# A change to a kernel

A Trainium2 kernel in raw Bass. Each change is traced through the code before it is run; then its result is given, and at the end why.

## The inputs

From the reference program:

~~~python
kernel_name = 'mk_cond_resid_d2_seqx_r4_e79b26'
~~~

The reference program's inputs, by name, type and shape:

~~~text
x: float32 [2, 1024, 256]
cond_1024: float32 [2, 256]
L0_cond_W_in: float32 [256, 256]
L0_cond_b_in: float32 [256]
L0_cond_Wih0: float32 [768, 256]
L0_cond_Whh0: float32 [768, 256]
L0_cond_bih0: float32 [768]
L0_cond_bhh0: float32 [768]
L0_cond_Wih1: float32 [768, 256]
L0_cond_Whh1: float32 [768, 256]
L0_cond_bih1: float32 [768]
L0_cond_bhh1: float32 [768]
L0_cond_W_out: float32 [256, 256]
L0_cond_b_out: float32 [256]
L0_cond_W_gate: float32 [256, 256]
L0_cond_b_gate: float32 [256]
L1_cond_router_W: float32 [512, 8]
L1_cond_router_bias: float32 [8]
L1_cond_w1: float32 [256, 512]
L1_cond_w3: float32 [256, 512]
L1_cond_w2: float32 [512, 256]
L1_cond_W1e: float32 [8, 256, 256]
L1_cond_W2e: float32 [8, 256, 256]
~~~

## The kernel

This version passes the check below.

~~~python
from contextlib import ExitStack
import concourse.bass as bass
from concourse import mybir
from concourse.alu_op_type import AluOpType as ALU
ACT = mybir.ActivationFunctionType
AX = mybir.AxisListType
F32 = mybir.dt.float32
P = 128
B, T, D = 2, 1024, 256
KT = D // P
NQ = 4
U = D // NQ
UB = U // 32
NGATE = 4
CH = 16
ROWS = CH * B
BODY = 8 * CH
LAG = CH + 4
ELT = 4
ROW = 2 + UB * ELT
STEP = B * ROW
HS, E, HE = 512, 8, 256
TB = 512
TG = BODY * B
MLAG = BODY + LAG + 5
SH = HS // P
UNITS = [("s", i) for i in range(SH)] + [("e", i) for i in range(E)]
TSTEP = 2 * BODY
HALF = TSTEP // 2
def places_biases(t):
    return CH <= t < T - CH
R, A = 0, 1
def r_first(l, j):
    return (j + LAG * l) % 8 != 6
def projection_pieces(l):
    return {8: (R, None), 10: (A, 0), 12: (A, 1)} if l == 0 else {1: (R, None), 2: (A, 0), 3: (A, 1)}
def mixing_pieces():
    free = [s for s in range(1, BODY) if s % CH > 3]
    pieces = [(i, q, kt) for i in range(KT, KT * B * T // TB) for q in range(2) for kt in range(KT)]
    return dict(zip(free, pieces))
class Mixture:
    def __init__(self):
        self.ops = {k: [] for k in ("pe", "act", "dve")}
        self.when, self.value, self.engine = {}, {}, {}
    def transfer(self, name, after, took):
        self.when[name], self.engine[name], self.value[name] = self.when[after] + took, "spread", 32
        assert self.half(name) == self.half(after)
    def add(self, engine, name, waits, issue, beside=False, even=False):
        last = self.ops[engine][-1][0] if self.ops[engine] else -1
        gap = lambda w: 2 if engine == "pe" and self.engine[w] != "pe" else 0 if engine != "pe" and self.engine[w] == "pe" else 1
        h = max([self.when[w] + gap(w) for w in waits] + [last + (0 if beside else 1)])
        while self.busy(engine, h) or even and h % 2:
            h += 1
        assert h < TSTEP, (name, h)
        done_before = [n for n, e in self.engine.items() if e == engine and self.when[n] // HALF == h // HALF]
        self.when[name], self.engine[name], self.value[name] = h, engine, len(done_before) + 1
        self.ops[engine].append((h, name, waits, issue))
    def busy(self, engine, h):
        j, part = (h // 2 + MLAG) % CH, h % 2
        if engine == "pe":
            return part == 1 or j in projection_pieces(1)
        if engine == "act":
            return ((j - LAG) if part else j) % CH in (1, 2)
        return (j, part) in ((13, 0), (3, 1))
    def half(self, name):
        return self.when[name] // HALF
    def total(self, engine, half):
        return sum(1 for n, e in self.engine.items() if e == engine and self.half(n) == half)
    def past_half(self, engine, half):
        mine = [o for o in self.ops[engine] if o[0] // HALF == half]
        late = [k for k, o in enumerate(mine) if any(self.half(w) != half for w in o[2])]
        if late or half == 0:
            k = max(late, default=0)
            return half, k + 1, mine[k][0]
        before = [o for o in self.ops[engine] if o[0] // HALF == half - 1]
        return half - 1, len(before), before[-1][0]
    def past_slot(self, half):
        return max(max(self.past_half(k, half)[2] for k in self.ops), half * HALF) // 2
def gru_moe_kernel(nc, a, out):
    with ExitStack() as ctx:
        def sb(name, *shape):
            return ctx.enter_context(nc.sbuf_tensor(name, list(shape), F32))
        def sem(name):
            return ctx.enter_context(nc.semaphore(name))
        w_in = sb("w_in", P, KT, D)
        w_x = [sb(f"w_x{l}", P, KT, NQ, 3 * U) for l in range(2)]
        w_h = [sb(f"w_h{l}", P, KT, NQ, 3 * U) for l in range(2)]
        biases = [sb(f"biases{l}", P, NGATE * U) for l in range(2)]
        w_out = sb("w_out", P, KT, D)
        w_gate = sb("w_gate", P, KT, D)
        w_r = sb("w_r", P, 2 * KT, E)
        w_1 = sb("w_1", P, KT, HS)
        w_3 = sb("w_3", P, KT, HS)
        w_2 = sb("w_2", P, SH, D)
        w_1e = sb("w_1e", P, E, KT, HE)
        w_2e = sb("w_2e", P, E, KT, D)
        b_in = sb("b_in", P, KT)
        b_out = sb("b_out", P, KT)
        b_gate = sb("b_gate", P, KT)
        b_r = sb("b_r", E, 1)
        cond = sb("cond", P, KT, B)
        ones = sb("ones", P, ROWS)
        x_t = sb("x_t", P, KT, T * B)
        mixed = sb("mixed", P, KT, T * B + ROWS)
        hist = sb("hist", P, KT, ROWS + T * B)
        w_b = [hist[:, 0, l * NQ * NGATE * U:(l + 1) * NQ * NGATE * U].rearrange("p (q u) -> p q u", q=NQ) for l in range(2)]
        in_bias = sb("in_bias", P, KT, B)
        gate_th = sb("gate_th", P, KT, B)
        gate1 = sb("gate1", P, KT, B)
        b_gate_half = sb("b_gate_half", P, KT)
        r_bias = sb("r_bias", E, B)
        stage = [sb(f"stage{l}", P, KT, ROWS) for l in range(2)]
        cells = [sb(f"cells{l}", P, CH * STEP) for l in range(2)]
        factors = [sb(f"factors{l}", P, STEP) for l in range(2)]
        n_first = [sb(f"n_first{l}", P, ROWS, UB, 3) for l in range(2)]
        r_pre = [sb(f"r_pre{l}", P, ROWS, UB) for l in range(2)]
        z_pre = [sb(f"z_pre{l}", P, ROWS, UB) for l in range(2)]
        n_second = [[sb(f"n_second{l}_{p}", P, ROWS, UB, 3) for p in range(2)] for l in range(2)]
        x2 = sb("x2", P, KT, TG)
        y = sb("y", P, KT, TG)
        NB = TG // 32
        score_th = sb("score_th", E, TG)
        scores = sb("scores", 32, 2, TG)
        by_tok = sb("by_tok", 32, 2, NB, 32)
        order = sb("order", 32, E)
        top = sb("top", 32, NB)
        rest = sb("rest", 32, NB, E)
        equal = sb("equal", 32, NB, E)
        lead = sb("lead", 32, NB)
        mask = sb("mask", 32, NB, E)
        sel = sb("sel", 32, NB, E)
        denom = sb("denom", 32, NB)
        big = sb("big", 32, NB)
        recip = sb("recip", 32, NB)
        tie = sb("tie", 32, NB)
        comb = sb("comb", 32, NB, 32)
        comb_t = sb("comb_t", P, TG)
        c_all = sb("c_all", P, E, TG)
        act_t = [sb(f"act_t{i}", P, KT, TG) for i in range(2)]
        mid = sb("mid", P, 2, TG)
        hid = [sb(f"hid{i}", P, KT, TG) for i in range(2)]
        weights = nc.dram_tensor("weights", (E, TG), F32, kind="Internal").ap()
        banks = [ctx.enter_context(nc.psum_tensor(f"bank{i}", [P, 512], F32)) for i in range(8)]
        r_sums = [[banks[l][:, p * U:(p + 1) * U] for p in range(2)] for l in range(2)]
        sums = [[banks[2 + l][:, p * NGATE * U:(p + 1) * NGATE * U] for p in range(2)] for l in range(2)]
        acc = banks[4][:, :].rearrange("p (m n) -> p m n", m=KT)
        ups = [banks[5 + i][:, :].rearrange("p (m n) -> p m n", n=TG) for i in range(2)]
        n_scan = [banks[7][:, 3 * B * UB * l:3 * B * UB * (l + 1)] for l in range(2)]
        s_ld = sem("s_ld")
        s_xld = [sem(f"s_xld{i}") for i in range(B * T // TB)]
        s_bld = sem("s_bld")
        s_wld = [sem(f"s_wld{l}") for l in range(2)]
        s_mld = sem("s_mld")
        s_set = sem("s_set")
        s_bias = sem("s_bias")
        s_zero = sem("s_zero")
        s_mps = sem("s_mps")
        s_cps = sem("s_cps")
        s_mix = sem("s_mix")
        s_gate = sem("s_gate")
        s_stg = sem("s_stg")
        s_bps = sem("s_bps")
        s_bsb = sem("s_bsb")
        s_x0 = sem("s_x0")
        s_hist = sem("s_hist")
        KINDS = ("r", "pe", "turn", "for_n", "n", "for_h", "h", "pool", "bias", "x", "xn", "go")
        sets = [[{k: sem(f"s_{k}{l}_{p}") for k in KINDS} for p in range(2)] for l in range(2)]
        m_sets = [{k: sem(f"m_{k}_{p}") for k in ("pe", "dve", "act", "spread", "out", "go")} for p in range(2)]
        def numbers(semaphores):
            nums = [s.num for s in semaphores.values()]
            assert nums == list(range(nums[0], nums[0] + len(nums)))
            return range(nums[0], nums[0] + len(nums))
        first_loads = [(w_in, "w_in"), (b_in, "b_in"), (cond, "cond"), (w_gate, "w_gate"), (b_gate, "b_gate"), (w_r, "w_r")]
        gru_loads = [[(w_x[l], f"w_x{l}"), (w_h[l], f"w_h{l}")] for l in range(2)]
        late_loads = [(w_out, "w_out"), (w_1, "w_1"), (w_3, "w_3"), (w_2, "w_2"), (w_1e, "w_1e"), (w_2e, "w_2e"),
                      (b_out, "b_out"), (b_r, "b_r")]
        NTB = B * T // TB
        def load_x(sp, nb):
            sp.dma_start(x_t[:, :, nb * TB:(nb + 1) * TB], a["x_t"][:, :, nb * TB:(nb + 1) * TB]).then_inc(s_xld[nb], 16)
        def own_rows(j):
            return slice(B * j, B * j + B)
        def cell_part(ap, e):
            return ap.rearrange("p (r x) -> p r x", x=ROW)[:, :, 2 + e::ELT]
        def step_rows(l, j):
            return cells[l][:, j * STEP:(j + 1) * STEP]
        def step_cells(l, j, first=2):
            return cells[l][:, j * STEP + first:(j + 1) * STEP - 2 + first]
        def held(l):
            return cell_part(cells[l][:], 1).rearrange("p r k -> p k r")
        def state_tile(l, j, kt):
            return held(l)[:, kt, 0:B * (j + 1)]
        def schedule(s0, n):
            for s in range(s0, s0 + n):
                yield s, (s if s < T else None), (s - LAG if 0 <= s - LAG < T else None)
        def by_columns(pe, ps, w, x, start, stop):
            for g in range(NQ):
                strip = slice(32 * g, 32 * g + 32)
                mm = pe.matmul(ps[strip], w[:, strip], x, start=start, stop=stop, tile_position=(0, 32 * g),
                               skip_group_check=True)
            return mm
        def feature_tile(w, m):
            return w[:, m * P:(m + 1) * P]
        def mix_input(pe, i, q, kt):
            nb, m = divmod(i, KT)
            if q == kt == 0:
                if m == 0:
                    pe.wait_ge(s_xld[nb], 16)
                if i >= 3:
                    pe.wait_ge(s_mix, B * (i - 2))
            at = TB // 2 * q
            mm = by_columns(pe, banks[4 + i % 3][:, at:at + TB // 2], feature_tile(w_in[:, kt], m),
                            x_t[:, kt, nb * TB + at:nb * TB + at + TB // 2], q == kt == 0, kt == KT - 1)
            if q == 1 and kt == KT - 1:
                mm.then_inc(s_mps, 1)
        def place_biases(pe, l):
            for p in range(2):
                for g in range(NQ):
                    strip = slice(32 * g, 32 * g + 32)
                    pe.matmul(sums[l][p][strip], ones[:, :], w_b[l][:, g, :], start=p == 0, stop=False,
                              tile_position=(0, 32 * g), skip_group_check=True)
                    mm = pe.matmul(r_sums[l][p][strip], ones[:, :], w_b[l][:, g, 2 * U:3 * U], start=p == 0, stop=False,
                                   tile_position=(0, 32 * g), skip_group_check=True)
            mm.then_inc(s_bps, 1)
        def project_r(pe, l, p):
            for kt in range(KT):
                for g in range(NQ):
                    pe.matmul(r_sums[l][p][32 * g:32 * g + 32], stage[l][:, kt, :], w_x[l][:, kt, g, U:2 * U],
                              start=False, stop=False, tile_position=(0, 32 * g), skip_group_check=True)
        def project_all(pe, l, p, kt):
            for g in range(NQ):
                mm = pe.matmul(sums[l][p][32 * g:32 * g + 32, U:], stage[l][:, kt, :], w_x[l][:, kt, g, :],
                               start=False, stop=False, tile_position=(0, 32 * g), skip_group_check=True)
            return mm
        def recur(pe, l, t):
            p, j = t // CH % 2, t % CH
            s = sets[l][p]
            if j:
                pe.wait_ge(s["h"], j)
            elif t >= CH:
                pe.wait_ge(sets[l][1 - p]["h"], CH)
            if j == CH - 1 and (l == 0 or t < T - 1):
                pe.wait_ge(s["go"], 1)
            if r_first(l, j):
                for kt in range(KT):
                    for g in range(NQ):
                        mm = pe.matmul(r_sums[l][p][32 * g:32 * g + B * (j + 1)], state_tile(l, j, kt), w_h[l][:, kt, g, 2 * U:],
                                       start=False, stop=False, tile_position=(0, 32 * g), skip_group_check=True)
                mm.then_inc(s["r"], 1)
            if j == 0:
                pe.wait_ge(sets[l][1 - p]["xn"], 1)
            if j == 3 and places_biases(t):
                pe.wait_ge(s["bias"], 2)
            width = 2 * U if r_first(l, j) else 3 * U
            for kt in range(KT):
                for g in range(NQ):
                    mm = pe.matmul(sums[l][p][32 * g:32 * g + B * (j + 1), 0:width], state_tile(l, j, kt), w_h[l][:, kt, g, 0:width],
                                   start=False, stop=False, tile_position=(0, 32 * g), skip_group_check=True)
            mm.then_inc(s["pe"], 1)
        def project_at(pe, l, s, staged):
            piece, kt = projection_pieces(l)[s % CH]
            p = s // CH % 2
            t = s if l == 0 else s - 1 - LAG
            if piece == R:
                pe.wait_ge(sets[0][p]["pool"], staged)
                if l == 1 and s // CH == 1:
                    pe.wait_ge(s_wld[1], 16 * len(gru_loads[1]))
                if t >= CH:
                    pe.wait_ge(sets[l][p]["bias"], 2)
                if t >= 0:
                    pe.wait_ge(sets[l][p]["turn"], 2 * (t % CH) + 1)
                project_r(pe, l, 1 - p)
            else:
                if t >= 0:
                    pe.wait_ge(sets[l][p]["turn"], 2 * (t % CH) + 2)
                mm = project_all(pe, l, 1 - p, kt)
                if kt == KT - 1:
                    mm.then_inc(sets[l][p]["x"], 1)
        def pe_slots(pe, s0, n, base):
            for s, t0, t1 in schedule(s0, n):
                j = s % CH
                if t0 is not None:
                    recur(pe, 0, t0)
                if s in MIXING:
                    mix_input(pe, *MIXING[s])
                if j in projection_pieces(1) and CH <= s < T + CH:
                    project_at(pe, 1, s, 1)
                mixture_at(pe, "pe", s, 0, base)
                if t1 is not None:
                    recur(pe, 1, t1)
                if j in projection_pieces(0) and s < T - CH:
                    project_at(pe, 0, s, 2)
                mixture_at(pe, "pe", s, 1, base)
        def blocks(ap):
            return ap.rearrange("p (b i) -> p b i", i=32)
        def turn_xn(v, l, p):
            v.transpose(n_second[l][p][:, :, :, 2].rearrange("p i b -> p b i"),
                        blocks(sums[l][p][:, 3 * U:])).then_inc(sets[l][1 - p]["xn"], 1)
        def dve_turn_r(v, l, t):
            p, j = t // CH % 2, t % CH
            s = sets[l][p]
            if r_first(l, j):
                v.wait_ge(s["r"], sum(r_first(l, i) for i in range(j + 1)))
                at = r_sums[l][p]
            else:
                v.wait_ge(s["pe"], j + 1)
                at = sums[l][p][:, 2 * U:3 * U]
            if j == CH - 1 and t < T - 1:
                v.wait_ge(s["go"], 1)
            v.transpose(r_pre[l][:].rearrange("p i b -> p b i"), blocks(at)).then_inc(s["turn"], 1)
        def dve_turn_nz(v, l, t):
            p, j = t // CH % 2, t % CH
            s = sets[l][p]
            v.wait_ge(s["pe"], j + 1)
            if j == 0:
                v.wait_ge(sets[l][1 - p]["xn"], 1)
            v.transpose(n_first[l][:, :, :, 2].rearrange("p i b -> p b i"), blocks(sums[l][p][:, 0:U])).then_inc(s["for_n"], 1)
            v.transpose(z_pre[l][:].rearrange("p i b -> p b i"), blocks(sums[l][p][:, U:2 * U])).then_inc(s["turn"], 1)
        def dve_n(v, l, t):
            p, j = t // CH % 2, t % CH
            s = sets[l][p]
            own = own_rows(j)
            v.wait_ge(s["for_n"], 2 * (j + 1))
            v.tensor_tensor_scan(n_scan[l], n_first[l][:, own].rearrange("p i b e -> p (i b e)"),
                                 n_second[l][p][:, own].rearrange("p i b e -> p (i b e)"), 0.0, ALU.mult, ALU.add)\
                .then_inc(s["n"], 1)
        def dve_h(v, l, t):
            p, j = t // CH % 2, t % CH
            s = sets[l][p]
            if j == 0:
                v.wait_ge(s["pool"], 1)
            v.wait_ge(s["for_h"], 2 * (j + 1))
            v.tensor_tensor_scan(step_cells(l, (j + 1) % CH, 0), factors[l][:, 2:], step_cells(l, j), 0.0, ALU.mult, ALU.add)\
                .then_inc(s["h"], 1)
        def dve_slots(v, s0, n, base):
            for s, t0, t1 in schedule(s0, n):
                c, j = divmod(s, CH)
                p = c % 2
                if t0 is not None and r_first(0, j):
                    dve_turn_r(v, 0, t0)
                if 0 <= s - 1 - LAG < T:
                    dve_h(v, 1, s - 1 - LAG)
                if t0 is not None and not r_first(0, j):
                    dve_turn_r(v, 0, t0)
                if t0 is not None:
                    dve_turn_nz(v, 0, t0)
                    dve_n(v, 0, t0)
                    if j == 13 and t0 < T - CH:
                        v.wait_ge(sets[0][p]["x"], 1)
                        turn_xn(v, 0, 1 - p)
                mixture_at(v, "dve", s, 0, base)
                if t0 is not None:
                    dve_h(v, 0, t0)
                if t1 is not None:
                    dve_turn_r(v, 1, t1)
                    dve_turn_nz(v, 1, t1)
                    dve_n(v, 1, t1)
                if CH <= s < T + CH and j == 3:
                    v.wait_ge(sets[1][p]["x"], 1)
                    turn_xn(v, 1, 1 - p)
                mixture_at(v, "dve", s, 1, base)
        def act_r(act, l, t):
            p, j = t // CH % 2, t % CH
            s = sets[l][p]
            own = own_rows(j)
            act.wait_ge(s["turn"], 2 * j + 1)
            if j == CH - 1 and t < T - 1:
                act.wait_ge(s["go"], 1)
            act.activation(n_second[l][p][:, own, :, 0], r_pre[l][:, own], ACT.Tanh, scale=0.5).then_inc(s["for_n"], 1)
            if j == 1 and places_biases(t):
                act.activation(r_sums[l][1 - p], biases[l][:, 2 * U:3 * U], ACT.Identity).then_inc(s["bias"], 1)
        def act_zn(act, l, t):
            p, j = t // CH % 2, t % CH
            s = sets[l][p]
            act.wait_ge(s["turn"], 2 * j + 2)
            act.activation(cell_part(factors[l][:], 2), z_pre[l][:, own_rows(j)], ACT.Tanh, scale=0.5)
            act.wait_ge(s["n"], j + 1)
            n = n_scan[l].rearrange("p (i b e) -> p i b e", i=B, e=3)[:, :, :, 2:]
            to = step_rows(l, j).rearrange("p (i x) -> p i x", x=ROW)[:, :, 2:].rearrange("p i (b e) -> p i b e", e=ELT)[:, :, :, 0::2]
            act.activation(to, n.to_broadcast([P, B, UB, 2]), ACT.Tanh).then_inc(s["for_h"], 1)
            if j == 2 and places_biases(t):
                act.activation(sums[l][1 - p], biases[l][:], ACT.Identity).then_inc(s["bias"], 1)
        def mixed_tanh(act, i, b):
            nb, m = divmod(i, KT)
            if b == 0:
                act.wait_ge(s_mps, i + 1)
            act.activation(mixed[:, m, nb * TB + b:(nb + 1) * TB:B], banks[4 + i % 3][:, b::B], ACT.Tanh,
                           bias=in_bias[:, m, b:b + 1]).then_inc(s_mix, 1)
        def act_slots(act, s0, n, base):
            for s, t0, t1 in schedule(s0, n):
                done = MIXING[s - 1][0] if s - 1 in MIXING and MIXING[s - 1][1:] == (1, KT - 1) else None
                if t0 is not None:
                    act_r(act, 0, t0)
                if done is not None:
                    mixed_tanh(act, done, 0)
                mixture_at(act, "act", s, 0, base)
                if t0 is not None:
                    act_zn(act, 0, t0)
                if t1 is not None:
                    act_r(act, 1, t1)
                if done is not None:
                    mixed_tanh(act, done, 1)
                mixture_at(act, "act", s, 1, base)
                if t1 is not None:
                    act_zn(act, 1, t1)
        def pool_half(pool, l, t):
            p, j = t // CH % 2, t % CH
            if j:
                pool.wait_ge(sets[l][p]["h"], j)
            elif t:
                pool.wait_ge(sets[l][1 - p]["go"], 1)
                pool.wait_ge(sets[l][1 - p]["h"], CH)
            pool.tensor_scalar(cell_part(step_rows(l, j), 3), cell_part(step_rows(l, j), 1), 0.5, None, ALU.mult)\
                .then_inc(sets[l][p]["for_h"], 1)
        def copy_states(pool, to, l, done):
            pool.tensor_copy(to[:, :, 0:ROWS - B], held(l)[:, :, B:])
            pool.tensor_copy(to[:, :, ROWS - B:], held(l)[:, :, 0:B]).then_inc(done, 1)
        def gate_history(pool, at, piece, done):
            kt, b = divmod(piece, B)
            rows = hist[:, kt, at + b:at + TG:B]
            gated = pool.tensor_scalar(rows, rows, gate1[:, kt, b:b + 1], None, ALU.mult)
            if piece == KT * B - 1:
                gated.then_inc(done, 1)
        def pool_slots(pool, s0, n, base):
            for s, t0, t1 in schedule(s0, n):
                c, j = divmod(s, CH)
                p = c % 2
                if t0 is not None:
                    pool_half(pool, 0, t0)
                if j == 0 and s <= T:
                    if s == T:
                        pool.wait_ge(sets[0][1 - p]["go"], 1)
                        pool.wait_ge(sets[0][1 - p]["h"], CH)
                    copy_states(pool, stage[1][:], 0, sets[0][p]["pool"])
                    if t0 is not None:
                        if c % (TB // ROWS) == TB // ROWS - 1 and c < T // CH - 1:
                            pool.wait_ge(s_mix, B * KT * ((c + 1) * ROWS // TB + 1))
                        pool.tensor_copy(stage[0][:], mixed[:, :, bass.ds(base + (c + 1) * ROWS, ROWS)])\
                            .then_inc(sets[0][p]["pool"], 1)
                if t1 is not None:
                    pool_half(pool, 1, t1)
                    if t1 % CH == 0:
                        now = sets[1][t1 // CH % 2]["pool"]
                        copy_states(pool, hist[:, :, t1 * B:t1 * B + ROWS], 1, now)
                    if t1 >= BODY and t1 % BODY < KT * B:
                        group = t1 // BODY * BODY
                        if t1 == group:
                            pool.wait_ge(sets[1][0]["pool"], 1)
                        gate_history(pool, ROWS + group * B - TG, t1 - group, sets[1][0]["pool"])
                if s == T + LAG:
                    pool.wait_ge(sets[1][1]["h"], CH)
                    copy_states(pool, hist[:, :, T * B:T * B + ROWS], 1, s_hist)
                    pool.wait_ge(s_hist, 1)
                    for piece in range(KT * B):
                        gate_history(pool, ROWS + T * B - TG, piece, s_hist)
        def sp_slots(sp, s0, n, base):
            for s, t0, t1 in schedule(s0, n):
                for l, t in ((0, t0), (1, t1)):
                    if t is not None and t % CH == 0:
                        p = t // CH % 2
                        now = sets[l][p]
                        sp.wait_ge(now["pe"], 1)
                        sp.wait_ge(now["turn"], 1)
                        sp.wait_ge(now["for_n"], 2)
                        sp.wait_ge(now["for_h"], 2)
                        sp.wait_ge(now["pool"], 2 - l)
                        sp.sem_clear(numbers(sets[l][1 - p]))
                        sp.sem_inc(now["go"], 1)
                m = s - MLAG
                if not 0 <= m < T:
                    continue
                for half in range(2):
                    if m % BODY != mix.past_slot(half):
                        continue
                    for k in mix.ops:
                        in_set, count, _ = mix.past_half(k, half)
                        sp.wait_ge(m_sets[in_set][k], count)
                    sp.sem_clear(numbers(m_sets[1 - half]))
                    sp.sem_inc(m_sets[half]["go"], 1)
                if m % BODY == mix.when["comb_t"] // 2:
                    wait_for(sp, "comb_t")
                    sp.dma_start(weights[:], comb_t[0:E, :]).then_inc(m_sets[mix.half("spread")]["spread"], 16)
                if m % BODY == mix.when["comb_t"] // 2 + 3:
                    sp.wait_ge(m_sets[mix.half("spread")]["spread"], 16)
                    sp.dma_start(c_all[:], weights[:].partition_broadcast(P)).then_inc(m_sets[mix.half("spread")]["spread"], 16)
                if m % BODY == mix.when["y11"] // 2:
                    sp.wait_ge(m_sets[1]["dve"], mix.value["y11"])
                    sp.dma_start(out[:, :, bass.ds(base + m // BODY * TG, TG)], y[:]).then_inc(m_sets[1]["out"], 16)
                    sp.wait_ge(m_sets[1]["out"], 16)
        mix = Mixture()
        def wait_for(eng, name):
            eng.wait_ge(m_sets[mix.half(name)][mix.engine[name]], mix.value[name])
        def mixture_at(eng, engine, s, part, base):
            m = s - MLAG
            if not 0 <= m < T:
                return
            group, h = m // BODY, m % BODY * 2 + part
            for at, name, waits, issue in mix.ops[engine]:
                if at != h:
                    continue
                for w in waits:
                    wait_for(eng, w)
                half = h // HALF
                if name == "out00" and group == 0:
                    eng.wait_ge(s_mld, 16 * len(late_loads))
                    eng.wait_ge(s_mix, B * NTB * KT)
                if name == "out00" and group > 0:
                    eng.wait_ge(m_sets[1]["dve"], mix.value["y11"])
                if name == "out00":
                    eng.wait_ge(sets[1][0]["pool"] if group < T // BODY - 1 else s_hist, 2)
                if mix.value[name] == mix.total(engine, half) and (group, half) != (T // BODY - 1, 1):
                    eng.wait_ge(m_sets[half]["go"], 1)
                issue(eng, base + group * TG).then_inc(m_sets[half][engine], 1)
        def product(ps, w, x, start, stop):
            if ps.shape[0] < P:
                return lambda pe, col: pe.matmul(ps, w, x, start=start, stop=stop, skip_group_check=True)
            return lambda pe, col: by_columns(pe, ps, w, x, start, stop)
        TH = TG // 2
        def tokens(q):
            return slice(TH * q, TH * q + TH)
        for m in range(KT):
            for kt in range(KT):
                mix.add("pe", f"out{m}{kt}", (), lambda pe, col, m=m, kt=kt: by_columns(
                    pe, ups[0][:, m], feature_tile(w_out[:, kt], m), hist[:, kt, bass.ds(col + ROWS, TG)], m == kt == 0, kt == KT - 1))
        for m in range(KT):
            for q in range(2):
                mix.add("dve", f"x2{m}{q}", (f"out{KT - 1}{KT - 1}",), lambda v, col, m=m, q=q: v.scalar_tensor_tensor(
                    x2[:, m, tokens(q)], ups[0][:, m, tokens(q)], b_out[:, m:m + 1],
                    x_t[:, m, bass.ds(col + TH * q, TH)], ALU.add, ALU.add), even=True)
        for kt in range(KT):
            mix.add("pe", f"route{kt}", ("x211",), product(ups[1][0:E, 0], w_r[:, kt], x2[:, kt], kt == 0, kt == KT - 1), beside=kt > 0)
        for b in range(B):
            mix.add("act", f"score{b}", (f"route{KT - 1}",), lambda act, col, b=b: act.activation(
                score_th[:, b::B], ups[1][0:E, 0, b::B], ACT.Tanh, bias=r_bias[:, b:b + 1], scale=0.5))
        def up(u):
            kind, i = UNITS[u]
            free = () if u == 0 else ("score1",) if u == 1 else (f"act{u - 2}_1" if UNITS[u - 2][0] == "e" else f"hid{u - 2}_1",)
            for h in range(2):
                for kt in range(KT):
                    if kind == "s":
                        w = feature_tile((w_1, w_3)[h][:, kt], i)
                    else:
                        w = feature_tile(w_1e[:, i, kt], h)
                    mix.add("pe", f"up{u}_{h}{kt}", free if h == kt == 0 else (),
                            product(ups[u % 2][:, h], w, x2[:, kt], h == kt == 0, kt == KT - 1))
        def nonlinear(u):
            kind, i = UNITS[u]
            bank, done = ups[u % 2], f"up{u}_{1}{KT - 1}"
            read = () if u < 2 else (last_hid(u - 2),)
            if kind == "s":
                mix.add("act", f"act{u}", (done,) + read, lambda act, col: act.activation(
                    act_t[u % 2][:, 0], bank[:, 0], ACT.Tanh, scale=0.5))
                for q in range(2):
                    mix.add("dve", f"mid{u}_{q}", (f"act{u}",), lambda v, col, q=q: v.scalar_tensor_tensor(
                        mid[:, u % 2, tokens(q)], act_t[u % 2][:, 0, tokens(q)], 1.0, bank[:, 0, tokens(q)], ALU.add, ALU.mult))
                freed = () if u < 2 else (f"down{u - 2}",)
                for q in range(2):
                    mix.add("dve", f"hid{u}_{q}", (f"mid{u}_{q}",) + freed, lambda v, col, q=q: v.scalar_tensor_tensor(
                        hid[u % 2][:, 0, tokens(q)], mid[:, u % 2, tokens(q)], 0.5, bank[:, 1, tokens(q)], ALU.mult, ALU.mult))
            else:
                for m in range(KT):
                    mix.add("act", f"act{u}_{m}", (done,) + read, lambda act, col, m=m: act.activation(
                        act_t[u % 2][:, m], bank[:, m], ACT.Gelu))
        def last_hid(u):
            return f"hid{u}_1" if UNITS[u][0] == "s" else f"hid{u}_{KT - 1}1"
        def weigh(u):
            kind, i = UNITS[u]
            if kind == "e":
                for m in range(KT):
                    for q in range(2):
                        mix.add("dve", f"hid{u}_{m}{q}", (f"act{u}_{m}", f"down{u - 2}") + (("spread",) if i == m == q == 0 else ()),
                                lambda v, col, m=m, q=q: v.tensor_tensor(hid[u % 2][:, m, tokens(q)], act_t[u % 2][:, m, tokens(q)],
                                                                         c_all[:, i, tokens(q)], ALU.mult), even=u < len(UNITS) - 2)
        def down(u):
            kind, i = UNITS[u]
            tiles = [w_2[:, i]] if kind == "s" else [w_2e[:, i, kt] for kt in range(KT)]
            for k, w in enumerate(tiles):
                for m in range(KT):
                    last = k == len(tiles) - 1 and m == KT - 1
                    name = f"down{u}" if last else f"down{u}_{k}{m}"
                    mix.add("pe", name, (last_hid(u),) if k == m == 0 else (),
                            product(acc[:, m], feature_tile(w, m), hid[u % 2][:, k], u == k == m == 0, u == len(UNITS) - 1 and last))
        per_expert = [32, NB, E]
        biased = by_tok[:, 1, :, 0:E]
        in_order = order[:].unsqueeze(1).to_broadcast(per_expert)
        each = lambda t: t[:].unsqueeze(2).to_broadcast(per_expert)
        flat = lambda t: t.rearrange("p n e -> p (n e)")
        def leader(k, after, values, chosen):
            return [
                (f"top{k}", after, lambda v, col: v.tensor_reduce(top[:], values, AX.X, ALU.max)),
                (f"equal{k}", f"top{k}", lambda v, col: v.tensor_tensor(equal[:], values, each(top), ALU.is_equal)),
                (f"place{k}", f"equal{k}", lambda v, col: v.tensor_tensor(equal[:], equal[:], in_order, ALU.mult)),
                (f"lead{k}", f"place{k}", lambda v, col: v.tensor_reduce(lead[:], equal[:], AX.X, ALU.max)),
                (f"chosen{k}", f"lead{k}", lambda v, col: v.tensor_tensor(chosen[:], equal[:], each(lead), ALU.is_equal)),
            ]
        ROUTE = [
            ("s", "score1", lambda v, col: v.tensor_scalar(scores[0:E, 0], score_th[:], 0.5, 0.5, ALU.mult, ALU.add)),
            ("s_bias", "s", lambda v, col: v.tensor_scalar(scores[0:E, 1], scores[0:E, 0], b_r[:, 0:1], None, ALU.add)),
            ("tok0", "s", lambda v, col: v.transpose(flat(by_tok[:, 0]), scores[:, 0])),
            ("tok1", "s_bias", lambda v, col: v.transpose(flat(by_tok[:, 1]), scores[:, 1])),
            *leader(1, "tok1", biased, mask),
            ("rest", "chosen1", lambda v, col: v.scalar_tensor_tensor(rest[:], mask[:], -1e30, biased, ALU.mult, ALU.add)),
            *leader(2, "rest", rest[:], sel),
            ("mask", "chosen2", lambda v, col: v.tensor_tensor(mask[:], mask[:], sel[:], ALU.add)),
            ("sel", "mask", lambda v, col: v.tensor_tensor(sel[:], mask[:], by_tok[:, 0, :, 0:E], ALU.mult)),
            ("denom", "sel", lambda v, col: v.tensor_reduce(denom[:], sel[:], AX.X, ALU.add)),
            ("big", "denom", lambda v, col: v.tensor_scalar(big[:], denom[:], 1e-9, None, ALU.is_gt)),
            ("dplus", "denom", lambda v, col: v.tensor_scalar(denom[:], denom[:], 1e-9, None, ALU.add)),
            ("recip", "dplus", lambda v, col: v.reciprocal(recip[:], denom[:])),
            ("tie", "big", lambda v, col: v.tensor_scalar(tie[:], big[:], -0.5, 0.5, ALU.mult, ALU.add)),
            ("scale", "recip", lambda v, col: v.tensor_tensor(recip[:], recip[:], big[:], ALU.mult)),
            ("w_tie", "tie", lambda v, col: v.tensor_tensor(mask[:], mask[:], tie[:].unsqueeze(2).to_broadcast(per_expert), ALU.mult)),
            ("w_sel", "scale", lambda v, col: v.tensor_tensor(sel[:], sel[:], recip[:].unsqueeze(2).to_broadcast(per_expert), ALU.mult)),
            ("comb", "w_sel", lambda v, col: v.tensor_tensor(comb[:, :, 0:E], sel[:], mask[:], ALU.add)),
            ("comb_t", "comb", lambda v, col: v.transpose(comb_t[0:32], flat(comb[:]))),
        ]
        def route(n):
            for name, after, issue in ROUTE[:n]:
                mix.add("dve", name, (after,), issue)
            del ROUTE[:n]
        for u in range(SH):
            up(u)
            if u >= 1:
                nonlinear(u - 1)
            route(3)
            if u >= 2:
                down(u - 2)
        nonlinear(SH - 1)
        route(len(ROUTE))
        down(SH - 2)
        down(SH - 1)
        mix.transfer("spread", "comb_t", 12)
        for q in range(2):
            up(SH + q)
        for q in range(2):
            nonlinear(SH + q)
        for u in range(SH + 2, len(UNITS) + 2):
            weigh(u - 2)
            if SH + 2 <= u - 1 < len(UNITS):
                nonlinear(u - 1)
            down(u - 2)
            if u < len(UNITS):
                up(u)
        for m in range(KT):
            for q in range(2):
                mix.add("dve", f"y{m}{q}", (f"down{len(UNITS) - 1}",), lambda v, col, m=m, q=q: v.scalar_tensor_tensor(
                    y[:, m, tokens(q)], acc[:, m, tokens(q)], 1.0 / 3.0, x2[:, m, tokens(q)], ALU.mult, ALU.add))
        MIXING = mixing_pieces()
        END = T + MLAG + 1
        def run(eng, slots_of):
            slots_of(eng, 0, END, 0)
        block = ctx.enter_context(nc.Block())
        NSET = 9
        @block.sync
        def _(sp):
            for t, name in first_loads:
                sp.dma_start(t[:], a[name]).then_inc(s_ld, 16)
            load_x(sp, 0)
            for t, name in gru_loads[0]:
                sp.dma_start(t[:], a[name]).then_inc(s_wld[0], 16)
            sp.wait_ge(s_set, 2)
            for l in range(2):
                sp.dma_start(w_b[l][0:1, :, U:NGATE * U], a[f"b_x{l}"]).then_inc(s_bld, 16)
                sp.dma_start(w_b[l][1:2, :, 0:3 * U], a[f"b_h{l}"]).then_inc(s_bld, 16)
            for nb in range(1, NTB):
                load_x(sp, nb)
            for t, name in gru_loads[1]:
                sp.dma_start(t[:], a[name]).then_inc(s_wld[1], 16)
            for t, name in late_loads:
                sp.dma_start(t[:], a[name]).then_inc(s_mld, 16)
            run(sp, sp_slots)
        @block.tensor
        def _(pe):
            pe.wait_ge(s_ld, 16 * len(first_loads))
            for m in range(KT):
                for kt in range(KT):
                    pe.matmul(banks[0][:, B * m:B * m + B], feature_tile(w_gate[:, kt], m), cond[:, kt, :],
                              start=(kt == 0), stop=(kt == KT - 1))
            for kt in range(KT):
                mm = pe.matmul(banks[1][0:E, 0:B], w_r[:, KT + kt, :], cond[:, kt, :], start=(kt == 0), stop=(kt == KT - 1))
            mm.then_inc(s_cps, 1)
            for i in range(KT):
                for q in range(2):
                    for kt in range(KT):
                        mix_input(pe, i, q, kt)
            pe.wait_ge(s_bld, 16 * 4)
            pe.wait_ge(s_gate, KT + 1)
            for l in range(2):
                place_biases(pe, l)
            pe.wait_ge(s_bsb, 1)
            pe.wait_ge(s_wld[0], 16 * len(gru_loads[0]))
            pe.wait_ge(s_stg, 1)
            project_r(pe, 0, 0)
            for kt in range(KT):
                mm = project_all(pe, 0, 0, kt)
            mm.then_inc(s_x0, 1)
            run(pe, pe_slots)
        @block.vector
        def _(v):
            for l in range(2):
                v.memset(w_b[l][:], 0.0).then_inc(s_set, 1)
            v.memset(ones[:], 1.0).then_inc(s_set, 1)
            for l in range(2):
                v.memset(n_first[l][:, :, :, 0], 0.0)
                v.memset(n_first[l][:, :, :, 1], 0.5)
                for p in range(2):
                    v.memset(n_second[l][p][:, :, :, 1], 0.5)
                v.memset(factors[l][:].rearrange("p (r x) -> p r x", x=ROW)[:, :, 0:2], 0.0)
                v.memset(cell_part(factors[l][:], 0), 0.0)
                v.memset(cell_part(factors[l][:], 1), -1.0)
                last = v.memset(cell_part(factors[l][:], 3), 0.5)
            last.then_inc(s_set, 1)
            v.wait_ge(s_ld, 16 * len(first_loads))
            v.tensor_scalar(b_gate_half[:], b_gate[:], 0.5, None, ALU.mult)
            for b in range(B):
                last = v.tensor_tensor(in_bias[:, :, b], b_in[:], cond[:, :, b], ALU.add)
            last.then_inc(s_bias, 1)
            v.memset(cells[0][:], 0.0).then_inc(s_set, 1)
            v.memset(scores[:], 0.0).then_inc(s_set, 1)
            v.memset(comb[:], 0.0).then_inc(s_set, 1)
            v.memset(comb_t[:], 0.0).then_inc(s_set, 1)
            for e in range(E):
                v.memset(order[:, e:e + 1], float(E - e))
            v.memset(mixed[:, :, T * B:], 0.0).then_inc(s_set, 1)
            v.wait_ge(s_gate, KT + 1)
            v.tensor_scalar(gate1[:], gate_th[:], 0.5, 1.5, ALU.mult, ALU.add).then_inc(s_bias, 1)
            for l in range(2):
                v.wait_ge(s_bps, l + 1)
                v.tensor_copy(biases[l][:], sums[l][0]).then_inc(s_bsb, 1)
            v.wait_ge(s_x0, 1)
            turn_xn(v, 0, 0)
            run(v, dve_slots)
        @block.scalar
        def _(act):
            act.wait_ge(s_bias, 1)
            act.wait_ge(s_cps, 1)
            for m in range(KT):
                act.activation(gate_th[:, m, :], banks[0][:, B * m:B * m + B], ACT.Tanh, bias=b_gate_half[:, m:m + 1], scale=0.5)\
                   .then_inc(s_gate, 1)
            act.activation(r_bias[:], banks[1][0:E, 0:B], ACT.Identity, scale=0.5).then_inc(s_gate, 1)
            for i in range(KT):
                for b in range(B):
                    mixed_tanh(act, i, b)
            act.wait_ge(s_gate, KT + 1)
            run(act, act_slots)
        @block.gpsimd
        def _(pool):
            pool.memset(cells[1][:], 0.0).then_inc(s_zero, 1)
            pool.wait_ge(s_zero, 1)
            pool.wait_ge(s_set, NSET)
            pool.wait_ge(s_mix, B * KT)
            pool.tensor_copy(stage[0][:], mixed[:, :, 0:ROWS]).then_inc(s_stg, 1)
            pool.wait_ge(s_bias, 2)
            pool.wait_ge(s_x0, 1)
            run(pool, pool_slots)
def _gate_columns(w, order):
    import numpy as np
    g = w.reshape((3, NQ, U) + w.shape[1:])
    g = np.stack([g[i] for i in order], axis=1)
    return np.moveaxis(g.reshape((NQ, 3 * U) + w.shape[1:]), (0, 1), (-2, -1))
def _state_rows(w):
    return w.reshape((NQ, UB, 32) + w.shape[1:]).swapaxes(1, 2).reshape((P, KT) + w.shape[1:])
def _rows(w):
    return w.reshape((-1, P) + w.shape[1:]).swapaxes(0, 1)
def kernel(**inputs):
    import numpy as np
    import concourse.bacc as bacc
    from concourse.bass_utils import run_bass_kernel_spmd
    i = {k: np.asarray(v) for k, v in inputs.items()}
    R, Z, N = 0, 1, 2
    tok = lambda v: v.transpose(2, 1, 0).reshape(D, T * B)
    arrays = {
        "x_t": _rows(tok(i["x"])), "cond": _rows(i["cond_1024"].T),
        "w_in": _rows(i["L0_cond_W_in"].T), "b_in": _rows(i["L0_cond_b_in"]),
        "w_out": _state_rows(i["L0_cond_W_out"].T), "b_out": _rows(i["L0_cond_b_out"]),
        "w_gate": _rows(_state_rows(i["L0_cond_W_gate"]).swapaxes(0, 1).reshape(D, D).T),
        "b_gate": _state_rows(i["L0_cond_b_gate"]),
        "w_r": _rows(i["L1_cond_router_W"]), "b_r": i["L1_cond_router_bias"].reshape(E, 1),
        "w_1": _rows(i["L1_cond_w1"]), "w_3": _rows(i["L1_cond_w3"]), "w_2": _rows(i["L1_cond_w2"]),
        "w_1e": i["L1_cond_W1e"].reshape(E, KT, P, HE).transpose(2, 0, 1, 3),
        "w_2e": i["L1_cond_W2e"].reshape(E, KT, P, D).transpose(2, 0, 1, 3),
    }
    for l in range(2):
        rows = _state_rows if l else _rows
        arrays[f"w_x{l}"] = rows(_gate_columns(i[f"L0_cond_Wih{l}"], (Z, R, N)))
        arrays[f"w_h{l}"] = _state_rows(_gate_columns(i[f"L0_cond_Whh{l}"], (N, Z, R)))
        arrays[f"b_x{l}"] = _gate_columns(i[f"L0_cond_bih{l}"], (Z, R, N))[None]
        arrays[f"b_h{l}"] = _gate_columns(i[f"L0_cond_bhh{l}"], (N, Z, R))[None]
    arrays = {k: np.ascontiguousarray(v) for k, v in arrays.items()}
    nc = bacc.Bacc("TRN2", target_bir_lowering=False, num_devices=1)
    a = {k: nc.dram_tensor(f"in_{k}", v.shape, F32, kind="ExternalInput").ap() for k, v in arrays.items()}
    out = nc.dram_tensor("out_y", (P, KT, T * B), F32, kind="ExternalOutput").ap()
    gru_moe_kernel(nc, a, out)
    r = run_bass_kernel_spmd(nc, [{f"in_{k}": v for k, v in arrays.items()}], core_ids=[0])
    y = r.results[0]["out_y"]
    return y.reshape(P, KT, T, B).transpose(3, 2, 1, 0).reshape(B, T, D)
~~~

## The check

Each version is built for the chip and then run in the instruction-level simulator with its race detector on. The run must end, and the outputs must be finite and agree with the reference within bounds. A version can fail by a data race, a semaphore race, a deadlock, NaN or inf, wrong values, a read of memory that it has not written, or a refusal by the build. The simulator fills memory that was never written with NaN and refuses most reads of bytes that still belong to an earlier tile.

## Change 1, to the kernel above

~~~diff
--- before.py
+++ after.py
@@ -15,7 +15,7 @@
 CH = 16
 ROWS = CH * B
 BODY = 8 * CH
-LAG = CH + 4
+LAG = CH + 3
 ELT = 4
 ROW = 2 + UB * ELT
 STEP = B * ROW
@@ -29,13 +29,12 @@
 HALF = TSTEP // 2
 def places_biases(t):
     return CH <= t < T - CH
-R, A = 0, 1
 def r_first(l, j):
     return (j + LAG * l) % 8 != 6
 def projection_pieces(l):
-    return {8: (R, None), 10: (A, 0), 12: (A, 1)} if l == 0 else {1: (R, None), 2: (A, 0), 3: (A, 1)}
+    return {10: 0, 12: 1} if l == 0 else {1: 0, 2: 1}
 def mixing_pieces():
-    free = [s for s in range(1, BODY) if s % CH > 3]
+    free = [s for s in range(1, BODY) if s % CH > 2]
     pieces = [(i, q, kt) for i in range(KT, KT * B * T // TB) for q in range(2) for kt in range(KT)]
     return dict(zip(free, pieces))
 class Mixture:
@@ -60,8 +59,8 @@
         if engine == "pe":
             return part == 1 or j in projection_pieces(1)
         if engine == "act":
-            return ((j - LAG) if part else j) % CH in (1, 2)
-        return (j, part) in ((13, 0), (3, 1))
+            return part == 1 or j == 2
+        return (j, part) in ((13, 0), (2, 1))
     def half(self, name):
         return self.when[name] // HALF
     def total(self, engine, half):
@@ -221,11 +220,6 @@
                     mm = pe.matmul(r_sums[l][p][strip], ones[:, :], w_b[l][:, g, 2 * U:3 * U], start=p == 0, stop=False,
                                    tile_position=(0, 32 * g), skip_group_check=True)
             mm.then_inc(s_bps, 1)
-        def project_r(pe, l, p):
-            for kt in range(KT):
-                for g in range(NQ):
-                    pe.matmul(r_sums[l][p][32 * g:32 * g + 32], stage[l][:, kt, :], w_x[l][:, kt, g, U:2 * U],
-                              start=False, stop=False, tile_position=(0, 32 * g), skip_group_check=True)
         def project_all(pe, l, p, kt):
             for g in range(NQ):
                 mm = pe.matmul(sums[l][p][32 * g:32 * g + 32, U:], stage[l][:, kt, :], w_x[l][:, kt, g, :],
@@ -249,7 +243,7 @@
             if j == 0:
                 pe.wait_ge(sets[l][1 - p]["xn"], 1)
             if j == 3 and places_biases(t):
-                pe.wait_ge(s["bias"], 2)
+                pe.wait_ge(s["bias"], 1)
             width = 2 * U if r_first(l, j) else 3 * U
             for kt in range(KT):
                 for g in range(NQ):
@@ -257,24 +251,20 @@
                                    start=False, stop=False, tile_position=(0, 32 * g), skip_group_check=True)
             mm.then_inc(s["pe"], 1)
         def project_at(pe, l, s, staged):
-            piece, kt = projection_pieces(l)[s % CH]
+            kt = projection_pieces(l)[s % CH]
             p = s // CH % 2
             t = s if l == 0 else s - 1 - LAG
-            if piece == R:
+            if kt == 0:
                 pe.wait_ge(sets[0][p]["pool"], staged)
                 if l == 1 and s // CH == 1:
                     pe.wait_ge(s_wld[1], 16 * len(gru_loads[1]))
                 if t >= CH:
-                    pe.wait_ge(sets[l][p]["bias"], 2)
-                if t >= 0:
-                    pe.wait_ge(sets[l][p]["turn"], 2 * (t % CH) + 1)
-                project_r(pe, l, 1 - p)
-            else:
-                if t >= 0:
-                    pe.wait_ge(sets[l][p]["turn"], 2 * (t % CH) + 2)
-                mm = project_all(pe, l, 1 - p, kt)
-                if kt == KT - 1:
-                    mm.then_inc(sets[l][p]["x"], 1)
+                    pe.wait_ge(sets[l][p]["bias"], 1)
+            if t >= 0:
+                pe.wait_ge(sets[l][p]["turn"], 2 * (t % CH) + 2)
+            mm = project_all(pe, l, 1 - p, kt)
+            if kt == KT - 1:
+                mm.then_inc(sets[l][p]["x"], 1)
         def pe_slots(pe, s0, n, base):
             for s, t0, t1 in schedule(s0, n):
                 j = s % CH
@@ -292,7 +282,8 @@
                 mixture_at(pe, "pe", s, 1, base)
         def blocks(ap):
             return ap.rearrange("p (b i) -> p b i", i=32)
-        def turn_xn(v, l, p):
+        def take_x(v, l, p):
+            v.tensor_copy(r_sums[l][p], sums[l][p][:, 2 * U:3 * U])
             v.transpose(n_second[l][p][:, :, :, 2].rearrange("p i b -> p b i"),
                         blocks(sums[l][p][:, 3 * U:])).then_inc(sets[l][1 - p]["xn"], 1)
         def dve_turn_r(v, l, t):
@@ -346,7 +337,7 @@
                     dve_n(v, 0, t0)
                     if j == 13 and t0 < T - CH:
                         v.wait_ge(sets[0][p]["x"], 1)
-                        turn_xn(v, 0, 1 - p)
+                        take_x(v, 0, 1 - p)
                 mixture_at(v, "dve", s, 0, base)
                 if t0 is not None:
                     dve_h(v, 0, t0)
@@ -354,9 +345,9 @@
                     dve_turn_r(v, 1, t1)
                     dve_turn_nz(v, 1, t1)
                     dve_n(v, 1, t1)
-                if CH <= s < T + CH and j == 3:
+                if CH <= s < T + CH and j == 2:
                     v.wait_ge(sets[1][p]["x"], 1)
-                    turn_xn(v, 1, 1 - p)
+                    take_x(v, 1, 1 - p)
                 mixture_at(v, "dve", s, 1, base)
         def act_r(act, l, t):
             p, j = t // CH % 2, t % CH
@@ -366,8 +357,6 @@
             if j == CH - 1 and t < T - 1:
                 act.wait_ge(s["go"], 1)
             act.activation(n_second[l][p][:, own, :, 0], r_pre[l][:, own], ACT.Tanh, scale=0.5).then_inc(s["for_n"], 1)
-            if j == 1 and places_biases(t):
-                act.activation(r_sums[l][1 - p], biases[l][:, 2 * U:3 * U], ACT.Identity).then_inc(s["bias"], 1)
         def act_zn(act, l, t):
             p, j = t // CH % 2, t % CH
             s = sets[l][p]
@@ -390,18 +379,17 @@
                 done = MIXING[s - 1][0] if s - 1 in MIXING and MIXING[s - 1][1:] == (1, KT - 1) else None
                 if t0 is not None:
                     act_r(act, 0, t0)
+                if t0 is not None:
+                    act_zn(act, 0, t0)
                 if done is not None:
                     mixed_tanh(act, done, 0)
                 mixture_at(act, "act", s, 0, base)
-                if t0 is not None:
-                    act_zn(act, 0, t0)
                 if t1 is not None:
                     act_r(act, 1, t1)
+                    act_zn(act, 1, t1)
                 if done is not None:
                     mixed_tanh(act, done, 1)
                 mixture_at(act, "act", s, 1, base)
-                if t1 is not None:
-                    act_zn(act, 1, t1)
         def pool_half(pool, l, t):
             p, j = t // CH % 2, t % CH
             if j:
@@ -689,7 +677,6 @@
             pe.wait_ge(s_bsb, 1)
             pe.wait_ge(s_wld[0], 16 * len(gru_loads[0]))
             pe.wait_ge(s_stg, 1)
-            project_r(pe, 0, 0)
             for kt in range(KT):
                 mm = project_all(pe, 0, 0, kt)
             mm.then_inc(s_x0, 1)
@@ -727,7 +714,7 @@
                 v.wait_ge(s_bps, l + 1)
                 v.tensor_copy(biases[l][:], sums[l][0]).then_inc(s_bsb, 1)
             v.wait_ge(s_x0, 1)
-            turn_xn(v, 0, 0)
+            take_x(v, 0, 0)
             run(v, dve_slots)
         @block.scalar
         def _(act):
~~~

### Trace

1. The diff, in order.
 - `LAG` goes from 20 to 19. This moves t1, `MLAG` (153 to 152) and `r_first(1, j)`.
 - `projection_pieces` loses its R piece. Layer 0 projects at j 10 and 12, layer 1 at j 1 and 2.
 - `mixing_pieces` frees j = 3.
 - `busy` changes the ACT and DVE slots.
 - `project_r` is gone, with its waits on `bias` and `turn`. The `bias` counts fall from 2 to 1.
 - `turn_xn` becomes `take_x`, which adds a DVE copy from `sums[l][p][:, 2U:3U]` (bank 2+l) to `r_sums[l][p]` (bank l). Layer 1 calls it at j == 2.
 - The ACT bias write into `r_sums` is gone.
 - `act_zn` moves ahead of the mixture work.
 - The prologue drops `project_r(pe, 0, 0)`, and DVE there calls `take_x(v, 0, 0)`.

2. Constants. P = 128, D = 256, U = 64, UB = 2, CH = 16, B = 2, ROWS = 32. `r_first(1, j)` tests (j + 19) % 8 != 6, so it is false at j = 3 and 11. `r_first(0, j)` is false at 6 and 14. Both are true at j = 0.

3. Is the new copy legal? It has one PSUM input, and its output is fp32 in PSUM. The Trainium skill's PSUM page allows VectorE one tensor input from PSUM and writes of 4-byte dtypes. It is legal.

4. Is its value right? The `w_x` columns are Z, R, N, placed from column U on, so columns 2U:3U hold bias plus x for R before any recurrent matmul of the chunk. Steps with `r_first` false use that same region through width 3U. Row j first receives the state at step j, so both places need bias plus x, and both have it. After the copy, `recur` accumulates with `start=False`. `place_biases` wrote all 64 columns of each parity over all four quadrants, with `start` only at p == 0. The PSUM page says VectorE writes leave the written bits alone, so the bits stay set and the matmul adds. The values close, provided that the copy comes before the matmul.

5. Does the copy come before the first recurrent R matmul, layer 0, t = 0? The PE prologue ends with `mm.then_inc(s_x0, 1)` and then calls `run(pe, pe_slots)`. At s = 0 comes `recur(pe, 0, 0)`, with p = 0 and j = 0. The line `if j:` is false and `elif t >= CH` is false. The `go` wait needs j == 15. `r_first(0, 0)` is true, so eight matmuls go to `r_sums[0][0]` rows 32g:32g+2, bank 0, with no wait at all. Only after them stands `if j == 0: pe.wait_ge(sets[l][1 - p]["xn"], 1)`.
 On DVE, `v.wait_ge(s_x0, 1)` is followed by `v.tensor_copy(r_sums[l][p], sums[l][p][:, 2 * U:3 * U])`, which writes all of `r_sums[0][0]`, bank 0. That copy begins once `s_x0` is 1, exactly when PE is issuing the matmuls. PE's earlier waits are `s_ld`, `s_bld`, `s_gate`, `s_bsb`, `s_wld[0]` and `s_stg`, and none comes from after the copy. `s_bsb` is incremented by the earlier bias copies. Nothing orders the two writes.

6. Was this order needed before? In the old code `project_r` wrote `r_sums` on PE itself, in queue order, and `turn_xn` read only `sums`. The `xn` wait ahead of the `sums` matmuls was enough. The new DVE write of `r_sums` lies outside that wait for t = 0.

7. Layer 1, t = 0, is at s = 19. DVE runs `take_x(v, 1, 0)` at the end of s = 18. PE at s = 19 first runs `recur(pe, 0, 19)`, which waits `sets[0][1]["h"] >= 3`. That third increment is `dve_h(v, 0, 18)`, issued before the `take_x` of s = 18. The `bias` wait at j == 3 is met by ACT at j == 2, and does not cover the copy either. `mix_input` may wait on `s_mix`, from ACT. `recur(pe, 1, 0)` then writes `r_sums[1][0]` before its `xn` wait. The same hole opens there.

8. A later chunk, layer 0, t = 16. PE waits `sets[0][0]["h"] >= 16`. `take_x(v, 0, 1)` ran on DVE at j = 13, ahead of the `dve_h` of t = 15. The PSUM page calls the VectorE queue strict FIFO, so the increment of h at 16 follows the copy. For layer 1, t = 16 is at s = 35. `take_x` is at s = 34 and `dve_h(v, 1, 15)` at s = 35 comes after it on DVE, while PE waits for that h. Later chunks are ordered, up to the last one.

9. Bank conflicts of the copy in a middle chunk. At j = 13 DVE has waited `r` and `pe` at 14 and `x` at 1, and PE cannot start t = 14 before `dve_h`. Bank 0 and bank 2 are quiet. For layer 1 at j == 2, `x` is waited and the next `recur` needs the 16th h. This closes.

10. Bias counts. ACT now increments `bias` once, at j == 2. `recur` at j == 3 waits 1, and `project_at` waits 1 when t >= CH. For layer 1 at s = 49, t = 29 and the bias for the other parity was written at t = 18. The counts agree. The set is cleared only at the next chunk's start, after `go` and its waits, and `for_n >= 2` on the new set covers the `xn` waits.

11. ACT order. `act_zn(act, 0, t0)` waits `n`, which depends on `dve_n`, on PE and on `act_r` already issued. Mixture work now follows it and no earlier item needs it within that slot. Bank 7: `dve_n(v, 1, t1)` follows `dve_h(v, 0, t0)`, which waited ACT's read through `for_h`. No cycle shows.

12. Build-time asserts in `Mixture.add` and `transfer` depend on the whole list schedule, which is not worked through here. ACT keeps every even half-slot but j = 2, so running out of 256 half-slots looks unlikely. That remains a smaller chance of refusal.

13. Weighing. The fault of step 5 is met first, at the very start of the recurrence: PE matmuls and the DVE copy write `r_sums[0][0]` in bank 0, and no semaphore lies between them. Step 7 repeats it for layer 1. It holds on every schedule, as an absence of order that a race detector looks for. If it went unseen the values might even survive, since the t = 0 state is zero, but the accesses would still be unordered and could collide in the bank. The forecast is a data race.

Verdict before the run: it fails with a data race (chance of passing: 4 in 100).

### Result

The version failed with a data race.

~~~text
PsumBankConflict: PSUM bank conflict (core 0): DVE WRITE(bank0) and the earlier PE WRITE(bank0) both use PSUM bank 0, partitions 0-31, and nothing orders them: the earlier instruction is PE instruction #83 and engine DVE is only synchronized with PE instructions through #78.
Prior Instruction I-1202 :  PE Matmult out=[dt.float32@bank0_set:[[512, 2], [1, 64]]] in=[dt.float32@w_h0_set+896:[[1536, 128], [1, 64]], dt.float32@cells0_set+7:[[320, 128], [10, 2]]] start_tensor_calc=False stop_tensor_calc=False tile_size=(128, 32) tile_position=(0, 0) 
Current Instruction I-39204 : DVE TensorCopy wait:S[s_x0]>=1 out=[dt.float32@bank0_set:[[512, 128], [1, 64]]] in=[dt.float32@bank2_set+128:[[512, 128], [1, 64]]] 
~~~

## Trying a fix

Step 5 found this: the copy I-39204 waits only `s_x0`, while matmul I-1202 (PE instruction #83) writes bank 0 before PE's `xn` wait. Moving that wait ahead of the R matmuls in `recur` also closes step 7's layer 1 hole.

~~~diff
--- before.py
+++ after.py
@@ -235,4 +235,6 @@
             if j == CH - 1 and (l == 0 or t < T - 1):
                 pe.wait_ge(s["go"], 1)
+            if j == 0:
+                pe.wait_ge(sets[l][1 - p]["xn"], 1)
             if r_first(l, j):
                 for kt in range(KT):
@@ -241,6 +243,4 @@
                                        start=False, stop=False, tile_position=(0, 32 * g), skip_group_check=True)
                 mm.then_inc(s["r"], 1)
-            if j == 0:
-                pe.wait_ge(sets[l][1 - p]["xn"], 1)
             if j == 3 and places_biases(t):
                 pe.wait_ge(s["bias"], 1)
~~~

The transpose that increments `xn` follows the copy on DVE, so the wait now covers both before R matmuls begin. DVE needs only `s_x0` at the start, and `x` from PE's s = 18 projection for layer 1, so no wait cycle appears. SP's `pe` wait still places the clear after this wait. Counts are unchanged. The remaining risk is a second fault in the changed mixture schedule, which the early stop may have hidden. Chance of passing: 85 in 100.

The patched version passed the check.

The run confirms that the moved `xn` wait orders the copy before the R matmuls, and the check found no second fault behind the first; the patched version was not run on a chip. It cures the fault. Given up is any overlap of the first R matmuls with `take_x` at t = 0 of each layer; later chunks already had it ordered by the `h` wait. The two hunks form one move, and no further place needs mending.

## Why change 1 failed

The rule comes from the Trainium skill's PSUM page: accesses of two engines to one bank and quadrant must be ordered by a semaphore, whatever addresses they touch. The page measured overlapping accesses as error 1004, with colliding DVE writes mostly dropped, so a chip is exposed too, whenever the two overlap (not run). Before the change `project_r` kept both writes on PE's queue.

The trace in hindsight. Step 5 decided it, with the right pair, bank and missing wait. Step 9 says `r` and `pe` were waited "at 14"; `pe` is 14, but `r` is 13, since `r_first(0, 6)` is false. Step 1 says `project_r` went "with its waits on `bias` and `turn`"; the `bias` wait stays, with count 1, and only the `turn` wait at `2 * (t % CH) + 1` goes. Step 5's list of PE's earlier waits leaves out `s_xld[0]`, which `mix_input` waits for in the prologue; a load increments it, so it does not order the copy either. None of these touches the finding. Step 7's hole in layer 1 at s = 19 is real in the code, but the message does not name it; the patched version orders it with the same moved wait. Its remark that `mix_input` may wait on `s_mix` does not fit that slot: the piece at s = 19 is (5, 0, 1), and `mix_input` waits only where `q == kt == 0`. Step 10's "after `go`" can hold only of the old set's `go`: SP clears the old set first and increments the new set's `go` after that. Step 12 rested on an unworked schedule; this version reached the simulator, so the build did not refuse it.

To carry over. When a write to a PSUM bank moves from PE to another engine, check that the other engine waits for PE's earlier matmuls into that bank and quadrant, and that a PE wait which covers the write stands above PE's next matmul there, at t = 0 of each layer as well, where the `h` waits are skipped.
